# A change to a kernel

A Trainium2 kernel in raw Bass. Each change is traced through the code before it is run; then its result is given, and at the end why.

## The inputs

From the reference program:

~~~python
kernel_name = 'mk_xattn_ffn_d2_seqx_r8_34f4f8'
~~~

The reference program's inputs, by name, type and shape:

~~~text
x: float32 [64, 64, 256]
ctx_2048: float32 [64, 64, 256]
L0_xattn_w_in: float32 [192, 64]
L0_xattn_b_in: float32 [192]
L0_xattn_w_out: float32 [64, 64]
L0_xattn_b_out: float32 [64]
L0_xattn_w_ct: float32 [64, 64]
L0_xattn_b_ct: float32 [64]
L0_ffn_weight: float32 [256, 256]
L0_ffn_scale: float32 [256]
L1_xattn_Wq: float32 [64, 64]
L1_xattn_bq: float32 [64]
L1_xattn_Wk: float32 [64, 64]
L1_xattn_bk: float32 [64]
L1_xattn_Wv: float32 [64, 64]
L1_xattn_bv: float32 [64]
L1_xattn_Wo: float32 [64, 64]
L1_xattn_bo: float32 [64]
L1_ffn_w_up_q: int32 [1024, 256]
L1_ffn_w_up_scale: float32 [1024, 4]
L1_ffn_b_up: float32 [1024]
L1_ffn_w_up_lora_a: float32 [256, 16]
L1_ffn_w_up_lora_b: float32 [16, 1024]
L1_ffn_w_down_q: int32 [256, 1024]
L1_ffn_w_down_scale: float32 [256, 16]
L1_ffn_b_down: float32 [256]
L1_ffn_w_down_lora_a: float32 [1024, 16]
L1_ffn_w_down_lora_b: float32 [16, 256]
~~~

## The kernel

This version passes the check below. Parts that the changes do not touch are left out, as marked.

~~~python
import concourse.bass as bass
from concourse import mybir
from contextlib import ExitStack
BATCH = 64
CH = 64
T = 256
HEADS = 8
HD = CH // HEADS
BAND = 64
FF = 1024
RANK = 16
QBLOCK = 64
P = 128
PAIRS = BATCH // 2
HPP = 2 * HEADS
PARTS = 3
SPLIT_ROWS = PARTS * PARTS * HD
SHIFT_ROW = 96
LN_EPS = 1e-5
FFN_EPS = 1e-7
MAX_NORM = 0.99
OUTSIDE = -1.0e30
WIN = T // 2 + BAND
RING = 3
FFN_BLOCKS = 8
VALUES_AT = (3, 2)
X_CHUNKS = 4
EARLY = PAIRS // X_CHUNKS
FF0_RING = 4
FF0_LAG = (2, 2, 4)
FIRST_CHUNK, SECOND_CHUNK = 6, 16
SCORE_BANKS = 3
AHEAD = 3
V_STEP = 4 * 32 + HD + 1
MINUS_ONES = -(1.0 + 383 / 2 ** 16)
COPY_ROW = 72
def at(r, k, ring=RING):
    i, u = r
    t = u + k
    return (i + t // ring, t % ring)
def num(r, ring=RING):
    return r[0] * ring + r[1]
def active(r, ring=RING):
    return not isinstance(r[0], int) or 0 <= num(r, ring) < PAIRS
JOBS = {
    "A": [("q", AHEAD), ("heads", -1), ("v", 2), ("mix", -2), ("max0", 1)],
    "B": [("max1", 0), ("k", AHEAD), ("back", -1), ("out", -1)],
}
FIRST_FULL, LAST_FULL = 2, PAIRS - 1 - AHEAD
def job_order(layer, bank, name, pair):
    jobs = [j for j in JOBS[bank] if layer == 0 or j[0] != "mix"]
    place = [j[0] for j in jobs].index(name)
    r = at(pair, -jobs[place][1])
    if isinstance(r[0], int):
        if not active(pair):
            return None
        n = sum(0 <= q + d < PAIRS for q in range(-AHEAD, num(r)) for _, d in jobs)
        return n + sum(0 <= num(r) + d < PAIRS for _, d in jobs[:place])
    before = sum(0 <= q + d < PAIRS for q in range(-AHEAD, FIRST_FULL) for _, d in jobs)
    return num(r) * len(jobs) + (before - FIRST_FULL * len(jobs) + place)
def build(nc, a, out):
# ... lines 62 to 64 left out
    ALU = mybir.AluOpType
    ACT = mybir.ActivationFunctionType
    AX = mybir.AxisListType
# ... lines 68 to 71 left out
    with stack:
        def sb(name, shape, dt=fp32):
            return stack.enter_context(nc.sbuf_tensor(name, shape, dt))
        def sem(name):
            return stack.enter_context(nc.semaphore(name))
        X = sb("X", [P, PAIRS, T])
# ... lines 78 to 101 left out
        V = sb("V", [P, RING, 2 * 4 * V_STEP])
# ... lines 103 to 112 left out
        rcp = sb("rcp", [P, HPP, 2])
        normed = sb("normed", [P, RING, 2, 2, CH])
        mixed_in = sb("mixed_in", [P, T])
        relu_out = rot[:, 0, :]
        gated = rot[:, 1, :]
        band_raw = rot[:, :, :].rearrange("p a t -> p (a t)")[:, 0:2 * WIN]
        ff = sb("ff", [P, PAIRS, T])
        ff0_xT = [probs[:, n // 2, n % 2 * T:(n % 2 + 1) * T] for n in range(FF0_RING)]
        ff0_xn = [probs[:, 2 + n // 2, n % 2 * T:(n % 2 + 1) * T] for n in range(FF0_RING)]
        junk = probs[:, 4, :].rearrange("p (a t) -> p a t", a=2)
        xT = (Ks[:, 0:2, :, :].rearrange("p a h t -> p (a h t)").bitcast(fp32)[:, 0:4 * T * 2]
              .rearrange("p (a b t) -> p a b t", a=2, b=2))
        ffn_raw = ff[:, 0:PAIRS // 2, :].rearrange("p (n k) t -> p n (k t)", k=2).bitcast(i32)
        ffn_scaled = ff[:, PAIRS // 2:PAIRS, :].rearrange("p (n k) t -> p n (k t)", k=2)
        lora = probs[0:RANK, :, :].rearrange("p h t -> p (h t)")
        lora_in = lora[:, 0:T + FF]
        lora_out = lora[:, T + FF:2 * (T + FF)]
        hidden = [Qs[:, 0:2, :, :].rearrange("p a h t -> p (a h t)").bitcast(fp32)
                  .rearrange("p (h t) -> p h t", h=FF // P), probs]
        bank = [stack.enter_context(nc.psum_tensor(f"bank{n}", [P, 512], fp32)) for n in range(8)]
        exp_bank, pv_bank = bank[2:4], bank[4]
        score_bank = [bank[0], bank[1], bank[5]]
        job_bank = {"A": bank[6], "B": bank[7]}
        max_bank = {b: job_bank[b][0:PARTS * HPP, 0:P // 2].bitcast(bf16) for b in "AB"}
        passed = sem("passed")
        weights0_in = sem("weights0_in")
        consts_in = sem("consts_in")
        rounded = sem("rounded")
        x_in = [sem(f"x_in{c}") for c in range(X_CHUNKS)]
        lora_loaded = sem("lora_loaded")
        weights1_in = sem("weights1_in")
        rope_in = sem("rope_in")
        ffn_in = sem("ffn_in")
        ff0_in = sem("ff0_in")
        stored = sem("stored")
        cleared_q = sem("cleared_q")
        cleared_s = sem("cleared_s")
        cleared_k = sem("cleared_k")
# ... lines 151 to 163 left out
        L = []
        for l in range(2):
            L.append({n: sem(f"L{l}_{n}") for n in (
                "xn_ready", "side_in0", "side_in1", "side_in2", "A_filled", "A_read", "B_filled", "B_read", "q_high", "k_high",
                "q_mid", "k_mid", "q_parts", "k_parts", "turned", "rot_mul", "rot_sum", "q_in0", "q_in1", "q_in2", "k_in0", "k_in1", "k_in2",
                "stack_in0", "stack_in1", "stack_in2", "scored", "maxed", "max_step0", "max_step1", "max_parts0", "max_parts1", "max_in0", "max_in1", "shifted", "exped",
                "masked", "mask_step", "pv_done", "heads_out", "rcp_done", "mixed", "relued", "gated")})
# ... lines 171 to 189 left out
        SCALE = float(HD) ** -0.5
        win_of = [WIN, T]
        start_of = [lambda blk: blk * BAND, lambda blk: 0]
        STACK_IN = PARTS * 16
        HB = FF // P
        CONSTS = 2
        PREP_JOBS = {-4: range(0, 2), -3: range(2, 5), -2: range(5, 8)}
        PREP_BLOCKS = FFN_BLOCKS
        PREP_BANKS = bank[2:5]
        JOBS_A = len(JOBS["A"]) * PAIRS
        FF0_LOADS = 4
        NORM_STEPS = 6
        CHUNK = 4
        chunk_xn = [xn[:, 0, :], xn[:, 1, :], side[:, 0, :], side[:, 1, :]]
        def upper(part):
            return part.bitcast(bf16)[:, 1::2]
        def bank_of(pair, h):
            return score_bank[(HPP * pair[1] + h) % SCORE_BANKS]
        def iterations(e, body, extra=None, last=True, first=-AHEAD, loop_from=1):
            for n in range(first, loop_from * RING):
                body((n // RING, n % RING))
                if extra:
                    extra(n)
            with e.Fori(loop_from, (LAST_FULL + 1) // RING) as i:
                for u in range(RING):
                    body((i, u))
            for n in range((LAST_FULL + 1) // RING * RING, PAIRS + (1 if last else 0)):
                body((n // RING, n % RING))
                if extra:
                    extra(n)
        def ff0_steps(step, between):
            for n in range(PAIRS + max(FF0_LAG)):
                between(n)
                step((n // FF0_RING, n % FF0_RING))
        def early(n, heads=range(HPP)):
            return (n // RING, n % RING), heads
        def ff0_early(pair):
            return isinstance(pair[0], int) and num(pair, FF0_RING) < 2 * FF0_RING - FF0_LAG[0]
        def ff0_bank(pair):
            return bank[2 + (pair[1] % 2 if ff0_early(pair) else pair[1])]
        TAIL = ((PAIRS - 1) // RING, (PAIRS - 1) % RING)
        TAIL_NORM = PAIRS - CHUNK
        def wait_job(e, s, l, b, name, pair, what):
            n = job_order(l, b, name, pair)
            if n is not None:
                e.wait_ge(s[f"{b}_{what}"], n + 1)
        def wait_bank(e, s, l, b, name, pair):
            n = job_order(l, b, name, pair)
            if not (isinstance(n, int) and n == 0):
                e.wait_ge(s[f"{b}_read"], n)
        def wait_some(e, s, value):
            if not (isinstance(value, int) and value <= 0):
                e.wait_ge(s, value)
        def wait_apart(e, *waits):
            for w, v in waits:
                if v is not None and not (isinstance(v, int) and v <= 0):
                    e.wait_ge(w, v)
                    if not isinstance(v, int):
                        e.sem_inc(passed, 1)
        def job_wait(s, l, b, name, pair, what):
            n = job_order(l, b, name, pair)
            return s[f"{b}_{what}"], None if n is None else n + 1
        block = stack.enter_context(nc.Block())
        def sync_attention(e, l):
            s = L[l]
            q_stack, k_stack = Qs[:, :, :, :].tensor, Ks[:, :, :, :].tensor
            def load_side(pair):
                if not active(pair):
                    return
                if l == 0:
                    wait_apart(e, (s["gated"], num(pair) - RING + 1))
                else:
                    wait_apart(e, job_wait(s, l, "A", "v", at(pair, -RING), "filled"))
                e.dma_start(side[:, pair[1], :], ctx_dram[l][num(pair)]).then_inc(s[f"side_in{pair[1]}"], 16)
            n, slot = PARTS * HD, HPP * T
# ... lines 265 to 278 left out
            def replicate(pair):
                if not active(pair):
                    return
                u = pair[1]
                first = u * slot
                e.wait_ge(s[f"q_in{u}"], (pair[0] + 1) * PARTS * 16)
                for i in range(1, PARTS):
                    e.dma_start(Qs[i * n:(i + 1) * n, u, :, :], Qs[0:n, u, :, :]).then_inc(s[f"stack_in{u}"], 16)
                e.wait_ge(s[f"k_in{u}"], (pair[0] + 1) * PARTS * 16)
                e.dma_start(bass.AP(k_stack, first, [[row, SPLIT_ROWS], [1, slot]]),
                            bass.AP(k_stack, first + COPY_ROW * row, [[row, n], [0, PARTS], [1, slot]])
                            ).then_inc(s[f"stack_in{u}"], 16)
            def shift_rows(pair, half):
                if not active(pair):
                    return
                wait_job(e, s, l, *(("A", "max0"), ("B", "max1"))[half], pair, "read")
                e.dma_start(Qs[SHIFT_ROW:SHIFT_ROW + PARTS, pair[1], half * HEADS:(half + 1) * HEADS, :],
                            max_rows[:, half, :]).then_inc(s[f"max_in{half}"], 16)
            def load_ffn(r):
                if l == 0 and not isinstance(r[0], int) and r[1] == 0:
                    block = r[0] - 1
                    e.dma_start(ffn_raw[:, bass.ds(block, 1), :], a["ffn_q"][:, bass.ds(block, 1), :]).then_inc(ffn_in, 16)
                    e.dma_start(ffn_scaled[:, bass.ds(block, 1), :],
                                a["ffn_s"][:, bass.ds(block, 1), :]).then_inc(ffn_in, 16)
            def iteration(r):
                load_ffn(r)
                load_side(at(r, AHEAD + 1 if l else 0))
                lay_out(at(r, 2))
                shift_rows(r, 1)
                replicate(at(r, 2))
                shift_rows(at(r, 1), 0)
# ... lines 310 to 314 left out
            def load_x(c):
                e.dma_start(X[:, c * EARLY:(c + 1) * EARLY, :],
                            x_dram[:, c * EARLY:(c + 1) * EARLY, :]).then_inc(x_in[c], 16)
# ... lines 318 to 334 left out
        def tensor_attention(e, l, extra=None):
            s = L[l]
            w = att_w[l]
            WQ, WK, WV, WO = 0, 1, 2, 3
            win, start = win_of[l], start_of[l]
            def score_head(pair, h):
                if not active(pair):
                    return
                n = num(pair) * HPP + h
                if h == 0:
                    e.wait_ge(s[f"stack_in{pair[1]}"], (pair[0] + 1) * STACK_IN)
                wait_some(e, s["maxed"], n - SCORE_BANKS + 1)
                dst = bank_of(pair, h)
                if l == 0:
                    nc.tensor.matmul(dst[:, 0:2 * win], ident16[:, :], band16[:, :], start=True, stop=False)
                for blk in range(2):
                    last = nc.tensor.matmul(dst[:, blk * win:(blk + 1) * win],
                                            Qs[0:SHIFT_ROW, pair[1], h, blk * P:(blk + 1) * P],
                                            Ks[0:SHIFT_ROW, pair[1], h, start(blk):start(blk) + win],
                                            start=(l == 1), stop=(l == 1 or blk == 1))
                last.then_inc(s["scored"], 1)
            def shifted_head(pair, h):
                if not active(pair):
                    return
                n = num(pair) * HPP + h
                if h % HEADS == 0:
                    e.wait_ge(s[f"max_in{h // HEADS}"], (num(pair) + 1) * 16)
                wait_some(e, s["exped"], n - 1)
                dst = exp_bank[h % 2]
                for blk in range(2):
                    last = nc.tensor.matmul(dst[:, blk * win:(blk + 1) * win],
                                            Ks[:, pair[1], h, blk * P:(blk + 1) * P],
                                            Qs[:, pair[1], h, start(blk):start(blk) + win],
                                            start=True, stop=True)
                last.then_inc(s["shifted"], 1)
            def values_group(pair, g):
# ... lines 371 to 381 left out
                for blk in range(2):
                    for j in range(4):
                        head = 4 * g + j
                        first = (g // 2 if l else 1 - g // 2) * T + start(blk)
                        column = (blk * 4 + g) * V_STEP + 32 * j - (g % 2) * (HD + 1)
                        last = nc.tensor.matmul(dst[32 * j:32 * j + 32, first:first + win],
                                                V[:, pair[1], column:column + 32],
                                                probs[:, head % 8, blk * win:(blk + 1) * win],
# ... lines 390 to 392 left out
            def project(b, name, pair, weight, source, wait):
                if not active(pair):
                    return
                wait()
                wait_bank(e, s, l, b, name, pair)
                nc.tensor.matmul(job_bank[b][:, 0:T], w[:, weight, :], source,
                                 start=True, stop=True).then_inc(s[f"{b}_filled"], 1)
            def cross_mix(pair):
                if not active(pair):
                    return
                wait_apart(e, (s["gated"], num(pair) + 1), (s["A_read"], job_order(l, "A", "mix", pair)))
                for here, there in ((slice(0, CH), slice(CH, P)), (slice(CH, P), slice(0, CH))):
                    last = nc.tensor.matmul(job_bank["A"][there, 0:T], w[here, 4, here], gated[here, :],
                                            start=True, stop=True)
                last.then_inc(s["A_filled"], 1)
            def project_out(pair):
                if not active(pair):
                    return
                wait_apart(e, job_wait(s, l, "B", "back", pair, "read"))
                for here in (slice(0, CH), slice(CH, P)):
                    last = nc.tensor.matmul(job_bank["B"][here, 0:T], w[here, WO, here], mixed_in[here, :],
                                            start=True, stop=True)
                last.then_inc(s["B_filled"], 1)
            def project_v(pair):
                if not active(pair):
                    return
                src = side if l else xn
                wait_bank(e, s, l, "A", "v", pair)
                for blk in range(2):
                    last = nc.tensor.matmul(job_bank["A"][:, blk * P:(blk + 1) * P],
                                            src[:, pair[1], blk * P:(blk + 1) * P], w[:, WV, :],
                                            start=True, stop=True)
                last.then_inc(s["A_filled"], 1)
            def turn_max(b, pair, half):
                if not active(pair):
                    return
                wait_apart(e, (s[f"{b}_read"], job_order(l, b, f"max{half}", pair)),
                        (s[f"max_parts{half}"], num(pair) + 1))
                nc.tensor.transpose(max_bank[b],
                                    upper(row_max[:, pair[1], half, :, :].rearrange("p n h -> p (n h)")),
                                    ident16[:, :]).then_inc(s[f"{b}_filled"], 1)
            def turn_heads(pair):
                if not active(pair):
                    return
                wait_bank(e, s, l, "A", "heads", pair)
                e.wait_ge(s["heads_out"], num(pair) + 1)
                for blk in range(2):
                    for seq in range(2):
                        last = nc.tensor.transpose(job_bank["A"][:, (2 * blk + seq) * P:(2 * blk + seq + 1) * P],
                                                   heads_sb[:, seq * T + blk * P:seq * T + (blk + 1) * P],
                                                   ident[:, :])
                last.then_inc(s["A_filled"], 1)
            def turn_back(pair):
                if not active(pair):
                    return
                wait_bank(e, s, l, "B", "back", pair)
                wait_job(e, s, l, "A", "heads", pair, "read")
                for blk in range(2):
                    last = nc.tensor.transpose(job_bank["B"][:, blk * P:(blk + 1) * P],
                                               normed[:, pair[1], blk, :, :].rearrange("p a c -> p (a c)"), ident[:, :])
                last.then_inc(s["B_filled"], 1)
            tail = {0: lambda: values_group(TAIL, 3), 2: lambda: turn_heads(TAIL), 4: lambda: turn_back(TAIL),
                    5: lambda: project_out(TAIL)}
            if l == 0:
                tail[6] = lambda: cross_mix(at(TAIL, -1))
                tail[8] = lambda: cross_mix(TAIL)
            def iteration(r, heads=range(HPP)):
                p1, p2, p3, m1 = at(r, 1), at(r, 2), at(r, AHEAD), at(r, -1)
                for h in heads:
                    if h == 3:
                        turn_max("B", r, 1)
                    if h == 1:
                        project("A", "q", p3, WQ, xn[:, p3[1], :],
                                lambda: e.wait_ge(s["xn_ready"], num(p3) + 1))
                    if h == 4 + l:
                        project("B", "k", p3, WK,
                                (side if l else xn)[:, p3[1], :],
                                lambda: l and e.wait_ge(s[f"side_in{p3[1]}"], (p3[0] + 1) * 16))
                    if h == 5:
                        turn_heads(m1)
                    if h == 8:
                        turn_back(m1)
                    if h == 8:
                        project_v(p2)
                    if h == 10:
                        project_out(m1)
                    if h == 10 and l == 0:
                        cross_mix(at(r, -2))
                    if h == 12:
                        turn_max("A", p1, 0)
                    score_head(p1, h)
                    shifted_head(r, h)
                    if h % 4 == VALUES_AT[l]:
                        values_group(m1 if h < 4 else r, (h // 4 - 1) % 4)
            def run(first):
                iterations(e, iteration, extra and (lambda n: extra(e, n)), last=False, first=first)
            return iteration, run, tail
        def tensor_prepare(e, n):
            if n not in PREP_JOBS:
                return
            for job in PREP_JOBS[n]:
                wait_some(e, prep_read, job - len(PREP_BANKS) + 1)
                dst = PREP_BANKS[job % len(PREP_BANKS)]
                if job < 4:
                    blk, half = job // 2, job % 2
                    last = nc.tensor.matmul(dst[:, :], lora_in[:, blk * P:(blk + 1) * P],
                                            lora_out[:, half * 512:(half + 1) * 512], start=True, stop=True)
                else:
                    for k in range(2):
                        hb = 2 * (job - 4) + k
                        last = nc.tensor.matmul(dst[:, k * T:(k + 1) * T],
                                                lora_in[:, T + hb * P:T + (hb + 1) * P],
                                                lora_out[:, FF:FF + T], start=True, stop=True)
                last.then_inc(prep_ps, 1)
            if n == -2:
                e.wait_ge(weights1_in, 2 * 16)
                wait_some(e, prep_read, PREP_BLOCKS - 2)
                for l in range(2):
                    last = nc.tensor.matmul(PREP_BANKS[PREP_BLOCKS % 3][:, l:l + 1], att_w[l][:, 3, :],
                                            att_b[l][:, 2:3], start=True, stop=True)
                last.then_inc(prep_ps, 1)
                e.wait_ge(prep_read, PREP_BLOCKS + 2)
        @block.tensor
        def _(e):
            e.wait_ge(lora_loaded, 2 * 16)
# ... lines 518 to 521 left out
            def ff0(pair):
# ... lines 523 to 532 left out
                if active(late, FF0_RING):
                    e.wait_ge(f_xTs, n + 1)
                    wait_some(e, f_keep, n - 1 if ff0_early(late) else n - FF0_RING + 1)
                    for blk in range(2):
                        last = nc.tensor.matmul(ff0_bank(late)[:, 0:T], ff0_xT[u][:, blk * P:(blk + 1) * P],
# ... lines 538 to 543 left out
            def between(n):
                if n in tail:
                    tail[n]()
                if n == 22:
                    iteration(*early(-3))
                if n == 27:
                    iteration(*early(-2, range(0, 6)))
                if n == 34:
                    iteration(*early(-2, range(6, HPP)))
# ... lines 553 to 556 left out
            def turn_chunk(c, cu):
                for j in range(CHUNK):
                    e.wait_ge(g_xn, c * CHUNK + j + 1)
                    if j == 0:
                        wait_some(e, g_xTs, 2 * c)
                    for blk in range(2):
                        last = nc.tensor.transpose(bank[blk][:, j * P:(j + 1) * P],
                                                   chunk_xn[j][:, blk * P:(blk + 1) * P], ident[:, :])
                    last.then_inc(g_xT, 1)
            def up_chunk(c, cu, beside={}):
                e.wait_ge(g_xTs, 2 * c + 2)
                for hb in range(HB):
                    if hb in beside:
                        beside[hb]()
                    wait_some(e, g_relu, HB * c + hb - 1)
                    for blk in range(2):
                        last = nc.tensor.matmul(bank[2 + hb % 2][:, :], up_w[:, blk, hb * P:(hb + 1) * P],
                                                xT[:, cu, blk, :], start=(blk == 0), stop=(blk == 1))
                    last.then_inc(g_up, 1)
            def down_chunk(c, cu):
                e.wait_ge(g_relu, HB * c + HB)
                for j in range(CHUNK):
                    wait_some(e, g_upd, CHUNK * c + j - 1)
                    for hb in range(HB):
                        last = nc.tensor.matmul(bank[4 + j % 2][:, 0:T],
                                                hidden[cu][:, hb, j * P:(j + 1) * P], down_w[:, hb, :],
                                                start=(hb == 0), stop=(hb == HB - 1))
                    last.then_inc(g_down, 1)
# ... lines 585 to 600 left out
        def scalar_attention(e, l, extra=None):
# ... lines 602 to 604 left out
            def exp_head(pair, h):
                if not active(pair):
                    return
                n = num(pair) * HPP + h
                e.wait_ge(s["shifted"], n + 1)
                if h % 4 == 0:
                    wait_some(e, s["pv_done"], num(pair) * 4 + h // 4 - 1)
                nc.scalar.activation(probs[:, h % 8, 0:2 * win], exp_bank[h % 2][:, 0:2 * win], ACT.Exp,
                                     scale=SCALE).then_inc(s["exped"], 1)
            def high_part(bk, name, pair, parts, column):
                if not active(pair):
                    return
                u = pair[1]
                wait_some(e, s[f"{name}_in{u}"], pair[0] * PARTS * 16)
                if l == 0:
                    wait_job(e, s, l, bk, name, pair, "filled")
                    nc.scalar.activation(parts[:, u, 0, :], job_bank[bk][:, 0:T], ACT.Identity,
                                         bias=b[:, column:column + 1]).then_inc(s[f"{name}_high"], 1)
                else:
                    e.wait_ge(s["rot_sum"], num(pair) * 2 + (1 if name == "q" else 2))
                    rest = q_rest if name == "q" else k_rest
                    nc.scalar.activation(parts[:, u, 0, :], rest[:, u, :],
                                         ACT.Copy).then_inc(s[f"{name}_high"], 1)
            def turn_rows(bk, name, pair, n, column):
                if not active(pair):
                    return
                wait_job(e, s, l, bk, name, pair, "filled")
                wait_some(e, s["rot_sum"], num(pair) * 2 - 1 + n)
                half = P // 2
                for here, there in ((slice(0, half), slice(half, P)), (slice(half, P), slice(0, half))):
                    nc.scalar.activation(rot[here, 2 * n + 1, :], job_bank[bk][there, 0:T], ACT.Identity,
                                         bias=b[there, column:column + 1]).then_inc(s["turned"], 1)
            def values_out(pair):
                if not active(pair):
                    return
                wait_job(e, s, l, "A", "v", pair, "filled")
                wait_some(e, s["pv_done"], (num(pair) - RING + 1) * 4)
                wide = V[:, pair[1], :].rearrange("p (n c) -> p n c", c=V_STEP)[:, :, 0:4 * 32]
                nc.scalar.activation(wide.rearrange("p n (j c) -> p n j c", c=32)[:, :, :, 0:HD],
                                     job_bank["A"][:, 0:2 * P].rearrange("p (n j d) -> p n j d", j=4, d=HD),
                                     ACT.Copy).then_inc(s["A_read"], 1)
            def heads_out(pair):
                if not active(pair):
                    return
                e.wait_ge(s["pv_done"], num(pair) * 4 + 4)
                wait_job(e, s, l, "A", "heads", at(pair, -1), "filled")
                nc.scalar.activation(heads_sb[:, :], pv_bank[:, :],
                                     ACT.Copy).then_inc(s["heads_out"], 1)
            def max_out(bk, pair, half):
                if not active(pair):
                    return
                wait_job(e, s, l, bk, f"max{half}", pair, "filled")
                wait_some(e, s[f"max_in{half}"], num(pair) * 16)
                nc.scalar.activation(max_rows[:, half, :], max_bank[bk], ACT.Copy).then_inc(s[f"{bk}_read"], 1)
            def back_out(pair):
                if not active(pair):
                    return
                wait_job(e, s, l, "B", "back", pair, "filled")
                nc.scalar.activation(mixed_in[:, :], job_bank["B"][:, 0:T], ACT.Copy).then_inc(s["B_read"], 1)
            def relu(pair):
                if not active(pair):
                    return
                wait_job(e, s, l, "B", "out", pair, "filled")
                wait_some(e, s["gated"], num(pair))
                nc.scalar.activation(relu_out, job_bank["B"][:, 0:T], ACT.Relu,
                                     bias=out_bias[:, 0:1]).then_inc(s["B_read"], 1)
            tail = {1: lambda: heads_out(TAIL), 4: lambda: back_out(TAIL)}
            if l == 0:
                tail[6] = lambda: relu(TAIL)
            def iteration(r, heads=range(HPP)):
                p1, p2, p3, m1 = at(r, 1), at(r, 2), at(r, AHEAD), at(r, -1)
                for h in heads:
                    if h == 2 and l == 0:
                        high_part("A", "q", p3, Qp, 0)
                    if h == 2 and l == 1:
                        turn_rows("A", "q", p3, 0, 0)
                    if h == 3:
                        max_out("B", r, 1)
                    if h == VALUES_AT[l] + 1:
                        heads_out(m1)
                    if h == 4 and l == 0:
                        high_part("B", "k", p3, Kp, 1)
                    if h == 5 and l == 1:
                        turn_rows("B", "k", p3, 1, 1)
                    if h == 6 and l == 1:
                        high_part("A", "q", p3, Qp, 0)
                    if h == 8:
                        back_out(m1)
                    if h == 9 and l == 1:
                        high_part("B", "k", p3, Kp, 1)
                    if h == 8:
                        values_out(p2)
                    if h == 10 and l == 0:
                        relu(m1)
                    if h == 12:
                        max_out("A", p1, 0)
                    exp_head(r, h)
            def run(first, loop_from=1):
                iterations(e, iteration, extra and (lambda n: extra(e, n)), last=False, first=first,
                           loop_from=loop_from)
            return iteration, run, tail
        def scalar_sqrt(first, end):
            nc.scalar.activation(rstd[:, first:end], var[:, first:end], ACT.Sqrt).then_inc(ln_std, 1)
        def scalar_edges(e, n):
            if n == 1:
                e.wait_ge(ln_var, 6)
                scalar_sqrt(FIRST_CHUNK, SECOND_CHUNK)
            if n == 9:
                e.wait_ge(ln_var, 7)
                scalar_sqrt(SECOND_CHUNK, PAIRS)
            if n == TAIL_NORM + 1:
                e.wait_ge(ln_var, 8)
                scalar_sqrt(0, TAIL_NORM)
        def scalar_loads(e, n):
            if n == 2:
                e.dma_start(rope[:, :, :], a["rope"]).then_inc(rope_in, 16)
                e.dma_start(ff0_w[:, :, :], a["ff0_w"].rearrange("(b p) n -> p b n", p=P)).then_inc(ff0_in, 16)
                e.dma_start(ff0_scale[:, :], a["ff0_scale"].partition_broadcast(P)).then_inc(ff0_in, 16)
                e.dma_start(up_b[:, :], a["up_b"]).then_inc(ff0_in, 16)
                e.dma_start(down_b[:, :], a["down_b"].partition_broadcast(P)).then_inc(ff0_in, 16)
        def scalar_prepare(e, n):
            scalar_loads(e, n)
            if n == -AHEAD:
                e.wait_ge(consts_in, CONSTS * 16)
                nc.scalar.activation(ident16[:, :], ident[:, :], ACT.Copy).then_inc(rounded, 1)
# ... lines 730 to 746 left out
        def _(e):
# ... lines 748 to 762 left out
            def ff0(pair):
                n, u = num(pair, FF0_RING), pair[1]
                if active(pair, FF0_RING):
                    e.wait_ge(f_xT, n + 1)
                    wait_some(e, f_mm, n - FF0_RING + 1)
                    nc.scalar.activation(ff0_xT[u], bank[u % 2][:, 0:T], ACT.Copy).then_inc(f_xTs, 1)
                late = at(pair, -FF0_LAG[1], FF0_RING)
                n, u = num(late, FF0_RING), late[1]
# ... lines 771 to 775 left out
            def root(chunk, first, end):
                e.wait_ge(f_sq, end)
                nc.scalar.activation(tmp[:, 0, first:end], sumsq[:, first:end], ACT.Sqrt).then_inc(f_root, 1)
            def tanh(chunk, first, end):
                e.wait_ge(f_norm, chunk + 1)
                nc.scalar.activation(tmp[:, 2, first:end], tmp[:, 1, first:end], ACT.Tanh).then_inc(f_tanh, 1)
# ... lines 782 to 807 left out
            def turn_out(c, cu):
                e.wait_ge(g_xT, CHUNK * c + CHUNK)
                wait_some(e, g_up, HB * c - HB)
                for blk in range(2):
                    nc.scalar.activation(xT[:, cu, blk, :], bank[blk][:, :], ACT.Copy).then_inc(g_xTs, 1)
            def relu_chunk(c, cu, beside={}):
                wait_some(e, g_down, CHUNK * c - CHUNK)
                for hb in range(HB):
                    if hb in beside:
                        beside[hb]()
                    e.wait_ge(g_up, HB * c + hb + 1)
                    nc.scalar.activation(hidden[cu][:, hb, :], bank[2 + hb % 2][:, :], ACT.Relu,
                                         bias=up_b[:, hb:hb + 1]).then_inc(g_relu, 1)
# ... lines 821 to 831 left out
        def split_max(e, engine, s, l, pair, half):
            if not active(pair):
                return
            parts, step = row_max[:, pair[1], half, :, :], s[f"max_step{half}"]
            wait_apart(e, (s["maxed"], num(pair) * HPP + HEADS * (half + 1)))
            engine.tensor_tensor(parts[:, 1, :], parts[:, 0, :], upper(parts[:, 0, :]), ALU.subtract).then_inc(step, 1)
            wait_apart(e, (step, num(pair) + 1))
            engine.tensor_tensor(parts[:, 2, :], parts[:, 1, :], upper(parts[:, 1, :]),
                                 ALU.subtract).then_inc(s[f"max_parts{half}"], 1)
        def vector_stats(e, pair_value, signal=None):
            nc.vector.bn_stats(stats[:, pair_value, :], X[:, pair_value, :]).then_inc(signal or ln_vec, 1)
# ... lines 843 to 857 left out
        def vector_rstd(e, round_, first, end):
            e.wait_ge(ln_std, round_)
            nc.vector.reciprocal(rstd[:, first:end], rstd[:, first:end]).then_inc(ln_ready, 1)
            e.wait_ge(ln_ready, round_)
        def vector_norm(e, round_, first, end, vec, base):
            vector_var(e, first, end, vec, base)
            vector_rstd(e, round_, first, end)
        def vector_prepare(e, n):
            for c in {-3: (1,), -2: (2, 3)}.get(n, ()):
                e.wait_ge(x_in[c], 16)
                for pair in range(c * EARLY, (c + 1) * EARLY):
                    vector_stats(e, pair, x_vec)
            if n == TAIL_NORM + 1:
                vector_norm(e, 3, 0, TAIL_NORM, ln_vec, n - 1)
            if n == -2:
                vector_norm(e, 2, EARLY, PAIRS, x_vec, PAIRS + NORM_STEPS)
        def ff0_update(e, n):
            nc.vector.scalar_tensor_tensor(out=X[:, n, :], in0=ff[:, n, :], scalar=gain[:, n:n + 1],
                                           in1=X[:, n, :], op0=ALU.mult, op1=ALU.add).then_inc(f_upd, 1)
            e.wait_ge(f_upd, n + 1)
            vector_stats(e, n, ff_vec)
        def gain_norm(e, chunk, first, end):
            c = slice(first, end)
            e.wait_ge(f_root, chunk + 1)
            nc.vector.tensor_scalar(tmp[:, 1, c], tmp[:, 0, c], FFN_EPS, None, ALU.max).then_inc(f_norm, 1)
            e.wait_ge(f_norm, chunk + 1)
            nc.vector.tensor_scalar(tmp[:, 3, c], tmp[:, 1, c], FFN_EPS, None, ALU.add).then_inc(f_step, 1)
            e.wait_ge(f_step, 8 * chunk + 1)
            nc.vector.reciprocal(tmp[:, 3, c], tmp[:, 3, c]).then_inc(f_step, 1)
# ... lines 887 to 919 left out
        def vector_edges(e, n):
            if n == TAIL_NORM + 1:
                vector_norm(e, 8, 0, TAIL_NORM, ln_vec, PAIRS + 2 * NORM_STEPS + n)
        def vector_apply(pair_value, dst, signal):
            nc.vector.tensor_scalar(dst, X[:, pair_value, :], mean[:, bass.ds(pair_value, 1)],
                                    rstd[:, bass.ds(pair_value, 1)], ALU.subtract, ALU.mult).then_inc(signal, 1)
        def vector_attention(e, l, extra=None, within=None):
# ... lines 927 to 929 left out
            def apply(pair):
                if not active(pair):
                    return
                if l == 0:
                    wait_job(e, s, l, "A", "v", at(pair, -RING), "filled")
                else:
                    wait_job(e, s, l, "A", "q", at(pair, -RING), "filled")
                vector_apply(num(pair), xn[:, pair[1], :], s["xn_ready"])
            def maximum(pair, h):
                if not active(pair):
                    return
                if h % HEADS == 0:
                    wait_job(e, s, l, *(("A", "max0"), ("B", "max1"))[h // HEADS], at(pair, -RING), "filled")
                e.wait_ge(s["scored"], num(pair) * HPP + h + 1)
                nc.vector.tensor_reduce(row_max[:, pair[1], h // HEADS, 0, h % HEADS * 2:h % HEADS * 2 + 2],
                                        bank_of(pair, h)[:, 0:2 * win].rearrange("p (b k) -> p b k", b=2),
                                        AX.X, ALU.max).then_inc(s["maxed"], 1)
            def rest_of(bk, name, pair, parts, rest, column):
                if not active(pair):
                    return
                e.wait_ge(s[f"{name}_high"], num(pair) + 1)
                wait_some(e, s[f"{name}_parts"], num(pair) - RING + 1)
                nc.vector.scalar_tensor_tensor(out=rest[:, pair[1], :], in0=job_bank[bk][:, 0:T],
                                               scalar=b[:, column:column + 1], in1=parts[:, pair[1], 0, :],
                                               op0=ALU.add, op1=ALU.subtract).then_inc(s[f"{bk}_read"], 1)
            def unpack(trip):
                e.wait_ge(ffn_in, trip * 32)
                here = bass.ds(trip - 1, 1)
                nc.vector.scalar_tensor_tensor(out=ffn_scaled[:, here, :], in0=ffn_raw[:, here, :], scalar=7.5,
                                               in1=ffn_scaled[:, here, :], op0=ALU.subtract,
                                               op1=ALU.mult).then_inc(dequant, 1)
            def rotate(bk, name, pair, n, column):
                if not active(pair):
                    return
                e.wait_ge(s["turned"], num(pair) * 4 + 2 * n + 2)
                wait_some(e, s["rot_sum"], num(pair) * 2 - 1 + n)
                nc.vector.scalar_tensor_tensor(out=rot[:, 2 * n, :], in0=job_bank[bk][:, 0:T],
                                               scalar=b[:, column:column + 1], in1=rope[:, 0, :],
                                               op0=ALU.add, op1=ALU.mult).then_inc(s[f"{bk}_read"], 1)
            def normalise(pair):
                if not active(pair):
                    return
                wait_job(e, s, l, "A", "heads", pair, "filled")
                turned = (job_bank["A"][:, :].rearrange("p (n c) -> p n c", c=32)[:, :, 0:2 * (HD + 1)]
                          .rearrange("p n (i d) -> p n i d", i=2))
                nc.vector.reciprocal(rcp[:, :, :], turned[:, :, :, HD]).then_inc(s["rcp_done"], 1)
                e.wait_ge(s["rcp_done"], num(pair) + 1)
                wait_job(e, s, l, "B", "back", at(pair, -RING), "filled")
                nc.vector.tensor_tensor(
                    normed[:, pair[1], :, :, :].rearrange("p a b (j i d) -> p (a b j) i d", i=2, d=HD),
                    turned[:, :, :, 0:HD], rcp[:, :, :].unsqueeze(3).broadcast_to([P, HPP, 2, HD]),
                    ALU.mult).then_inc(s["A_read"], 1)
            def update(pair):
                if not active(pair):
                    return
                bk, last = ("A", "mix") if l == 0 else ("B", "out")
                wait_job(e, s, l, bk, last, pair, "filled")
                bias = b[:, 4:5] if l == 0 else out_bias[:, 1:2]
                nc.vector.scalar_tensor_tensor(out=X[:, num(pair), :], in0=job_bank[bk][:, 0:T], scalar=bias,
                                               in1=X[:, num(pair), :], op0=ALU.add,
                                               op1=ALU.add).then_inc(s[f"{bk}_read"], 1)
                wait_job(e, s, l, bk, last, pair, "read")
                vector_stats(e, num(pair))
            tail = {3: lambda: normalise(TAIL), 8: lambda: update(TAIL)}
            if l == 0:
                tail[6] = lambda: update(at(TAIL, -1))
            def iteration(r):
                p1, p3, m1 = at(r, 1), at(r, AHEAD), at(r, -1)
                for h in range(HPP):
                    if within and isinstance(r[0], int):
                        within(e, num(r), h)
                    if h == 5:
                        normalise(m1)
                    if h == 6:
                        apply(at(r, AHEAD + 1))
                    if h == (11, 10)[l]:
                        update(m1 if l else at(r, -2))
                    maximum(p1, h)
                    if h == 2 and l == 1:
                        rotate("A", "q", p3, 0, 0)
                    if h == 5 and l == 1:
                        rotate("B", "k", p3, 1, 1)
                    if h == 2 and l == 0:
                        rest_of("A", "q", p3, Qp, q_rest, 0)
                    if h == 4 and l == 0:
                        rest_of("B", "k", p3, Kp, k_rest, 1)
                    if l == 0 and h == 12 and r[1] == 1 and not isinstance(r[0], int):
                        unpack(r[0])
                    if l == 0 and h in (0, HEADS):
                        split_max(e, nc.vector, s, l, p1 if h else r, 1 - h // HEADS)
            def run(first, loop_from=1):
                iterations(e, iteration, extra and (lambda n: extra(e, n)), last=False, first=first,
                           loop_from=loop_from)
            return apply, iteration, run, tail
        @block.vector
        def _(e):
# ... lines 1026 to 1033 left out
            apply((0, 0))
            run(-AHEAD)
            def ff0(pair):
                n, u = num(pair, FF0_RING), pair[1]
                if active(pair, FF0_RING):
                    wait_some(e, f_xT, n - FF0_RING + 1)
                    vector_apply(n, ff0_xn[u], f_xn)
                late = at(pair, -FF0_LAG[2], FF0_RING)
                n, u = num(late, FF0_RING), late[1]
                if active(late, FF0_RING):
                    e.wait_ge(f_sq, n + 1)
                    nc.vector.tensor_copy(ff[:, n, :], ff0_bank(late)[:, 0:T]).then_inc(f_keep, 1)
# ... lines 1046 to 1074 left out
            def norm_chunk(c):
                for j in range(CHUNK):
                    wait_some(e, g_xT, (c - 1) * CHUNK + j + 1)
                    vector_apply(c * CHUNK + j, chunk_xn[j], g_xn)
            def update_chunk(c):
                for j in range(CHUNK):
                    e.wait_ge(g_down, c * CHUNK + j + 1)
                    e.wait_ge(g_bias, c * CHUNK + j + 1)
                    nc.vector.tensor_tensor(X[:, c * CHUNK + j, :], bank[4 + j % 2][:, 0:T],
                                            X[:, c * CHUNK + j, :], ALU.add).then_inc(g_upd, 1)
# ... lines 1085 to 1094 left out
        def pool_attention(e, l, extra=None):
# ... lines 1096 to 1115 left out
            def rot_sum(bk, name, pair, n, rest):
                if not active(pair):
                    return
                e.wait_ge(s["turned"], num(pair) * 4 + 2 * n + 2)
                nc.gpsimd.tensor_tensor(rot[:, 2 * n + 1, :], rot[:, 2 * n + 1, :], rope[:, 1, :],
                                        ALU.mult).then_inc(s["rot_mul"], 1)
                wait_job(e, s, l, bk, name, pair, "read")
                e.wait_ge(s["rot_mul"], num(pair) * 2 + n + 1)
                wait_some(e, s[f"{name}_parts"], num(pair) - RING + 1)
                nc.gpsimd.tensor_tensor(rest[:, pair[1], :], rot[:, 2 * n, :], rot[:, 2 * n + 1, :],
                                        ALU.add).then_inc(s["rot_sum"], 1)
# ... lines 1127 to 1132 left out
                def keep(blk, lo, width, base, sign):
                    part = probs[:, first:first + 4, blk * WIN + lo:blk * WIN + lo + width]
                    return nc.gpsimd.affine_select(out=part, in_=part, compare_op=ALU.is_ge, fill=0.0, base=base,
                                                   pattern=[[0, 4], [-sign, width]], channel_multiplier=sign)
# ... lines 1137 to 1141 left out
            def add_unpacked(trip):
                wait_apart(e, (dequant, trip))
                here = bass.ds(trip - 1, 1)
                nc.gpsimd.tensor_tensor(ffn_w[:, here, :], ffn_w[:, here, :], ffn_scaled[:, here, :],
                                        ALU.add).then_inc(ffn_ready, 1)
            def gate(pair):
                if not active(pair):
                    return
                wait_job(e, s, l, "B", "out", pair, "read")
                e.wait_ge(s[f"side_in{pair[1]}"], (pair[0] + 1) * 16)
                wait_job(e, s, l, "A", "mix", at(pair, -1), "filled")
                nc.gpsimd.tensor_tensor(gated, relu_out, side[:, pair[1], :],
                                        ALU.mult).then_inc(s["gated"], 1)
# ... lines 1155 to 1174 left out
        def pool_prepare(e, n):
            if n == PAIRS - 1:
                e.wait_ge(ff0_in, FF0_LOADS * 16)
                for blk in range(2):
                    nc.gpsimd.tensor_tensor(ff0_w[:, blk, :], ff0_w[:, blk, :], ff0_scale[:, :],
                                            ALU.mult).then_inc(ff0_scaled, 1)
        @block.gpsimd
        def _(e):
# ... lines 1183 to 1185 left out
            ones = V[:, :, :].rearrange("p a (n c) -> p (a n) c", c=V_STEP)[:, :, 0:4 * 32]
            nc.gpsimd.memset(ones.rearrange("p n (j c) -> p n j c", c=32)[:, :, :, HD:HD + 1], 1.0).then_inc(cleared_q, 1)
            pool_attention(e, 0, pool_prepare)
            e.wait_ge(rope_in, 16)
            pool_attention(e, 1)
            def add_bias(c):
                for j in range(CHUNK):
                    e.wait_ge(g_xn, c * CHUNK + j + 1)
                    nc.gpsimd.tensor_tensor(X[:, c * CHUNK + j, :], X[:, c * CHUNK + j, :], down_b[:, :],
                                            ALU.add).then_inc(g_bias, 1)
            with e.Fori(0, PAIRS // CHUNK) as c:
                add_bias(c)
def _bd(m):
    import numpy as np
    z = np.zeros_like(m)
    return np.block([[m, z], [z, m]])
def _layouts(i):
# ... lines 1203 to 1218 left out
    rope = np.tile(np.repeat(cs, HEADS, axis=0), (2, 1, 1))
# ... lines 1220 to 1223 left out
    def spread(per_sequence):
        m = per_sequence.reshape(2, HD, HEADS, *per_sequence.shape[1:])
        return m.swapaxes(0, 1).reshape(P, *per_sequence.shape[1:])
    def blocks(m):
        return m.reshape(-1, P, m.shape[1]).swapaxes(0, 1).reshape(P, FFN_BLOCKS // 2, 512)
    w0 = [spread(_bd(w).T).T if n < 2 else _bd(w) for n, w in enumerate(w0)]
    w1 = [spread(_bd(w).T).T if n < 2 else _bd(w) for n, w in enumerate(w1)]
    b0 = [spread(np.tile(b, 2)) if n < 2 else np.tile(b, 2) for n, b in enumerate(b0)]
    b1 = [spread(np.tile(b, 2)) if n < 2 else np.tile(b, 2) for n, b in enumerate(b1)]
# ... lines 1233 to 1249 left out
def kernel(**inputs):
# ... lines 1251 to 1255 left out
    for name, value in _layouts(inputs).items():
        value = np.ascontiguousarray(value)
        arrays[f"in_{name}"] = value
        aps[name] = nc.dram_tensor(f"in_{name}", value.shape, mybir.dt.from_np(value.dtype),
                                   kind="ExternalInput").ap()
    out = nc.dram_tensor("out", (BATCH, CH, T), mybir.dt.float32, kind="ExternalOutput").ap()
# ... lines 1262 to 1265 left out
~~~

## The check

Each version is built for the chip and then run in the instruction-level simulator with its race detector on. The run must end, and the outputs must be finite and agree with the reference within bounds. A version can fail by a data race, a semaphore race, a deadlock, NaN or inf, wrong values, a read of memory that it has not written, or a refusal by the build. The simulator fills memory that was never written with NaN and refuses most reads of bytes that still belong to an earlier tile. The race detector takes semaphore waits and drains, with what follows from them, as order. Queue order serves between TensorE's matmuls and transposes, except in the row-tile case below; on another engine it does not order a compute instruction's write after an earlier compute instruction's read, whatever the distance. It also counts as data races, when nothing orders them, two engines on one PSUM bank and 32-partition quadrant, reads included; two matmuls from different row tiles of one tiling mode into one bank and quadrant; and two Pool instructions in which different Q7 cores both read or both write the same 16 partitions, the cores being counted from each operand's start partition. A wait on an engine's compute instruction covers its earlier compute instructions. Most reads of SBUF or PSUM bytes last written under another tensor's name are refused, padding included.

## Change 1, to the kernel above

~~~diff
--- before.py
+++ after.py
@@ -29,7 +29,7 @@
 FF0_RING = 4
 FF0_LAG = (2, 2, 4)
 FIRST_CHUNK, SECOND_CHUNK = 6, 16
-SCORE_BANKS = 3
+SCORE_BANKS = 4
 AHEAD = 3
 V_STEP = 4 * 32 + HD + 1
 MINUS_ONES = -(1.0 + 383 / 2 ** 16)
@@ -43,7 +43,7 @@
 def active(r, ring=RING):
     return not isinstance(r[0], int) or 0 <= num(r, ring) < PAIRS
 JOBS = {
-    "A": [("q", AHEAD), ("heads", -1), ("v", 2), ("mix", -2), ("max0", 1)],
+    "A": [("q", AHEAD), ("v", 2), ("heads", -1), ("max0", 1), ("mix", -2)],
     "B": [("max1", 0), ("k", AHEAD), ("back", -1), ("out", -1)],
 }
 FIRST_FULL, LAST_FULL = 2, PAIRS - 1 - AHEAD
@@ -131,8 +131,9 @@
                   .rearrange("p (h t) -> p h t", h=FF // P), probs]
         bank = [stack.enter_context(nc.psum_tensor(f"bank{n}", [P, 512], fp32)) for n in range(8)]
         exp_bank, pv_bank = bank[2:4], bank[4]
-        score_bank = [bank[0], bank[1], bank[5]]
-        job_bank = {"A": bank[6], "B": bank[7]}
+        score_bank = [bank[0], bank[1], bank[5], bank[6]]
+        heads_bank = bank[7]
+        job_bank = {"A": heads_bank[:, 0:T], "B": heads_bank[:, T:2 * T]}
         max_bank = {b: job_bank[b][0:PARTS * HPP, 0:P // 2].bitcast(bf16) for b in "AB"}
         passed = sem("passed")
         weights0_in = sem("weights0_in")
@@ -435,10 +436,11 @@
                 if not active(pair):
                     return
                 wait_bank(e, s, l, "A", "heads", pair)
+                wait_bank(e, s, l, "B", "back", pair)
                 e.wait_ge(s["heads_out"], num(pair) + 1)
                 for blk in range(2):
                     for seq in range(2):
-                        last = nc.tensor.transpose(job_bank["A"][:, (2 * blk + seq) * P:(2 * blk + seq + 1) * P],
+                        last = nc.tensor.transpose(heads_bank[:, (2 * blk + seq) * P:(2 * blk + seq + 1) * P],
                                                    heads_sb[:, seq * T + blk * P:seq * T + (blk + 1) * P],
                                                    ident[:, :])
                 last.then_inc(s["A_filled"], 1)
@@ -468,18 +470,18 @@
                         project("B", "k", p3, WK,
                                 (side if l else xn)[:, p3[1], :],
                                 lambda: l and e.wait_ge(s[f"side_in{p3[1]}"], (p3[0] + 1) * 16))
-                    if h == 5:
+                    if h == 6:
+                        project_v(p2)
+                    if h == 8:
                         turn_heads(m1)
-                    if h == 8:
+                    if h == 11:
                         turn_back(m1)
-                    if h == 8:
-                        project_v(p2)
-                    if h == 10:
-                        project_out(m1)
-                    if h == 10 and l == 0:
-                        cross_mix(at(r, -2))
                     if h == 12:
                         turn_max("A", p1, 0)
+                    if h == 14:
+                        project_out(m1)
+                    if h == 14 and l == 0:
+                        cross_mix(at(r, -2))
                     score_head(p1, h)
                     shifted_head(r, h)
                     if h % 4 == VALUES_AT[l]:
@@ -688,16 +690,16 @@
                         turn_rows("B", "k", p3, 1, 1)
                     if h == 6 and l == 1:
                         high_part("A", "q", p3, Qp, 0)
-                    if h == 8:
+                    if h == 11:
                         back_out(m1)
                     if h == 9 and l == 1:
                         high_part("B", "k", p3, Kp, 1)
-                    if h == 8:
+                    if h == 6:
                         values_out(p2)
-                    if h == 10 and l == 0:
-                        relu(m1)
                     if h == 12:
                         max_out("A", p1, 0)
+                    if h == 14 and l == 0:
+                        relu(m1)
                     exp_head(r, h)
             def run(first, loop_from=1):
                 iterations(e, iteration, extra and (lambda n: extra(e, n)), last=False, first=first,
@@ -970,7 +972,7 @@
                 if not active(pair):
                     return
                 wait_job(e, s, l, "A", "heads", pair, "filled")
-                turned = (job_bank["A"][:, :].rearrange("p (n c) -> p n c", c=32)[:, :, 0:2 * (HD + 1)]
+                turned = (heads_bank[:, :].rearrange("p (n c) -> p n c", c=32)[:, :, 0:2 * (HD + 1)]
                           .rearrange("p n (i d) -> p n i d", i=2))
                 nc.vector.reciprocal(rcp[:, :, :], turned[:, :, :, HD]).then_inc(s["rcp_done"], 1)
                 e.wait_ge(s["rcp_done"], num(pair) + 1)
@@ -998,11 +1000,11 @@
                 for h in range(HPP):
                     if within and isinstance(r[0], int):
                         within(e, num(r), h)
-                    if h == 5:
+                    if h == 8:
                         normalise(m1)
                     if h == 6:
                         apply(at(r, AHEAD + 1))
-                    if h == (11, 10)[l]:
+                    if h == 15:
                         update(m1 if l else at(r, -2))
                     maximum(p1, h)
                     if h == 2 and l == 1:
~~~

### Trace

1. The diff in order.
- `SCORE_BANKS` goes from 3 to 4; it feeds `bank_of` and the `maxed` wait of `score_head`.
- `JOBS["A"]` becomes q, v, heads, max0, mix; it feeds `job_order`, hence every `A_filled` and `A_read` count.
- `score_bank` gains bank[6]. `heads_bank` is bank[7]. `job_bank["A"]` is its columns 0:256 and `job_bank["B"]` its columns 256:512.
- `turn_heads` gets a wait on `B_read` and writes all 512 columns of `heads_bank`.
- PE slots: v h6, heads h8, back h11, out and mix h14.
- ACT slots: `back_out` h11, `values_out` h6, `relu` h14.
- DVE: `normalise` reads `heads_bank` and moves to h8; `update` moves to h15.

2. Do four score banks keep write and read apart? `bank_of` gives (16*u + h) % 4 = h % 4, since 16 is a multiple of 4. Across ring slots u = 0, 1, 2 and back to 0 the sequence continues unbroken. Head n waits `maxed` >= n - 3, so head n-4 has been reduced before its bank is rewritten. Pair 0 h0..h3 use banks 0, 1, 5, 6 without a wait, and h4 waits `maxed` >= 1, covering bank[0]. The two stages use the same count, so this part closes.

3. Does the A order match the PE's emission? Per iteration: `project("A","q")` h1, `project_v` h6, `turn_heads` h8, `turn_max("A")` h12, `cross_mix` h14. That is the new list. For pair index r = 5 in layer 0, `job_order` gives q(8) = k, v(7) = k+1, heads(4) = k+2, max0(6) = k+3, mix(3) = k+4. B emits max1 h3, k h4 or h5, back h11, out h14, matching its list. In the tail, A emits heads(31), mix(30), mix(31), which are the remaining active jobs in order. Counts agree.

4. Can the moved slots deadlock? `turn_heads(m1)` at h8 waits for all A jobs before it, the last being v, released by `values_out` at ACT h6, and for B's k, read by DVE at h4 or h5. It also waits `heads_out`, issued on ACT at h4 or h3. `turn_back` at h11 waits for heads read, which `normalise` signals at DVE h8. `normalise` waits only for its own reciprocal and a B back of three pairs earlier besides heads. `project_out` at h14 waits for `back_out` at ACT h11. `cross_mix` of r-2 needs `gated` of r-2, whose relu ran one iteration earlier. `update` at DVE h15 needs mix from PE h14, and the next q waits for that read. No cycle appears among the printed lines.

5. Are the new operands legal? `job_bank[b]` is now a slice of a tensor; every use slices it again, up to column T = 256, which fits. `max_bank` takes 64 fp32 columns as 128 bf16 columns, inside each half. `turn_heads` ends at column 512, one bank. All printed matmuls into bank[7] have `start=True, stop=True`; nothing accumulates there, so the clearing of bits over the whole bank harms no partial sum.

6. The remaining matter is the shared bank. The A and B protocols use separate semaphores: `wait_bank` for a B job waits only on `B_read`, one for an A job only on `A_read`. Only `turn_heads` got both. The Trainium skill's page "PSUM — Partial Sum Buffer" says that a different address in the same bank and quadrant still collides between two engines, so disjoint columns do not help. What then orders a B write against an A read?

7. First trip, layer 0, r = -3, so p3 = 0. At h1 the PE issues q: it waits `xn_ready` >= 1, `job_order` is 0, so `wait_bank` emits nothing. It writes bank[7] columns 0:256 on 128 partitions and sets `A_filled` to 1. At h3 `turn_max("B", -3)` is inactive. At h4 `project("B","k",0)` runs `lambda: l and ...`, which for l = 0 waits for nothing; `job_order("B","k",0)` is 0 as max1 of pair -3 is inactive, so again no wait. `score_head(-2)` and `shifted_head(-3)` are inactive; `values_group(m1)` concerns pair -4 or r itself, neither real, though its lines are partly left out. So k writes bank[7] columns 256:512 directly behind q.

8. The other side: ACT `high_part("A","q",0)` waits `A_filled` >= 1 and then reads `job_bank["A"][:, 0:T]`, bank[7] on 128 partitions. It signals `q_high`, which the PE's k never waits for. DVE `rest_of("A","q",0)` waits `q_high`, reads the same bank and signals `A_read`. The PE's k waits for neither. ACT's read and the PE's write of bank[7], all four quadrants, are unordered in both directions: the read waits for q only, and q precedes k on the PE. That is a bank conflict. In the old layout these were bank[6] and bank[7].

9. Does a steady trip supply an order by chance? At r = 5, h3, `turn_max("B",5,1)` waits `B_read` for the previous out and `max_parts1` >= 6, from DVE's `split_max` at h0, which precedes `rest_of` at h2. The preceding `score_head` h2 waits `maxed` for a head three back, earlier than DVE's h2. `shifted_head` h2 waits `exped` of head 0, before ACT's `high_part` at h2. None covers the q reads. The transpose writes partitions 0 to 47 of bank[7], in quadrants 0 and 1, which ACT and DVE read in full. The conflict recurs there.

10. Other places, briefly. ACT's `high_part("B","k")` can likewise overlap DVE's `rest_of` on A, as reads of two engines count too. `project_v` at h6 waits `A_read` only, while DVE may still read k in the B half. `turn_max("A")` at h12 can meet ACT's `back_out` from h11, since it waits `A_read` and `max_parts0` only.

11. Weighing: counts, order of jobs, operands and score ring hold. The missing cross-waits between the halves of bank[7] leave the PE's k write for pair 0 unordered with ACT's q read, already in the first active iteration. Nothing in the order depends on timing, so a detector working from semaphores should report it whatever the schedule. The forecast is a data race by PSUM bank conflict, before any value is compared.

Verdict before the run: it fails with a data race (chance of passing: 2 in 100).

### Result

The version failed with a data race.

~~~text
PsumBankConflict: PSUM bank conflict (core 0): Activation READ(bank7) and the earlier PE WRITE(bank7) both use PSUM bank 7, partitions 0-31, and nothing orders them: the earlier instruction is PE instruction #4 and engine Activation is only synchronized with PE instructions through #3.
Prior Instruction I-723 :  PE Matmult out=[dt.float32@bank7_set+256:[[512, 128], [1, 256]]] in=[dt.float32@xn_set:[[768, 128], [1, 256]], dt.float32@att_w0_set+128:[[640, 128], [1, 128]]] start_tensor_calc=True stop_tensor_calc=True tile_size=(128, 128) tile_position=(0, 0)  update:S[L0_B_filled]++1
Current Instruction I-5789 : ACT Activation wait:S[L0_A_filled]>=1 out=[dt.bfloat16@Qp_set:[[2304, 128], [1, 256]]] in=[dt.float32@bank7_set:[[512, 128], [1, 256]], dt.float32@att_b0_set:[[5, 128], [1, 1]], 1, 0] func=ActivationFunctionType.Identity  update:S[L0_q_high]++1
~~~

## Trying a fix

Step 8 found this fault: Prior Instruction I-723, PE instruction #4, is pair 0's k write at bank7+256, updating `L0_B_filled`; I-5789 is ACT's q read, waiting only for `L0_A_filled`, hence PE through #3. Every bank[7] fill must wait for both read counts, including places in steps 9 and 10.

~~~diff
--- before.py
+++ after.py
@@ -48,8 +48,12 @@
 }
 FIRST_FULL, LAST_FULL = 2, PAIRS - 1 - AHEAD
-def job_order(layer, bank, name, pair):
+OTHER_PLACE = {"q": 0, "max1": 1, "k": 1, "v": 2, "heads": 2, "back": 3, "max0": 3, "out": 4, "mix": 4}
+def job_order(layer, bank, name, pair, other=False):
     jobs = [j for j in JOBS[bank] if layer == 0 or j[0] != "mix"]
     place = [j[0] for j in jobs].index(name)
     r = at(pair, -jobs[place][1])
+    if other:
+        jobs = [j for j in JOBS["B" if bank == "A" else "A"] if layer == 0 or j[0] != "mix"]
+        place = OTHER_PLACE[name]
     if isinstance(r[0], int):
         if not active(pair):
@@ -235,8 +239,11 @@
             if n is not None:
                 e.wait_ge(s[f"{b}_{what}"], n + 1)
+        def other_read(s, l, b, name, pair):
+            return s["B_read" if b == "A" else "A_read"], job_order(l, b, name, pair, True)
         def wait_bank(e, s, l, b, name, pair):
             n = job_order(l, b, name, pair)
             if not (isinstance(n, int) and n == 0):
                 e.wait_ge(s[f"{b}_read"], n)
+            wait_some(e, *other_read(s, l, b, name, pair))
         def wait_some(e, s, value):
             if not (isinstance(value, int) and value <= 0):
@@ -402,5 +409,6 @@
                 if not active(pair):
                     return
-                wait_apart(e, (s["gated"], num(pair) + 1), (s["A_read"], job_order(l, "A", "mix", pair)))
+                wait_apart(e, (s["gated"], num(pair) + 1), (s["A_read"], job_order(l, "A", "mix", pair)),
+                           other_read(s, l, "A", "mix", pair))
                 for here, there in ((slice(0, CH), slice(CH, P)), (slice(CH, P), slice(0, CH))):
                     last = nc.tensor.matmul(job_bank["A"][there, 0:T], w[here, 4, here], gated[here, :],
@@ -410,5 +418,5 @@
                 if not active(pair):
                     return
-                wait_apart(e, job_wait(s, l, "B", "back", pair, "read"))
+                wait_apart(e, job_wait(s, l, "B", "back", pair, "read"), other_read(s, l, "B", "out", pair))
                 for here in (slice(0, CH), slice(CH, P)):
                     last = nc.tensor.matmul(job_bank["B"][here, 0:T], w[here, WO, here], mixed_in[here, :],
@@ -429,5 +437,5 @@
                     return
                 wait_apart(e, (s[f"{b}_read"], job_order(l, b, f"max{half}", pair)),
-                        (s[f"max_parts{half}"], num(pair) + 1))
+                        (s[f"max_parts{half}"], num(pair) + 1), other_read(s, l, b, f"max{half}", pair))
                 nc.tensor.transpose(max_bank[b],
                                     upper(row_max[:, pair[1], half, :, :].rearrange("p n h -> p (n h)")),
@@ -437,5 +445,4 @@
                     return
                 wait_bank(e, s, l, "A", "heads", pair)
-                wait_bank(e, s, l, "B", "back", pair)
                 e.wait_ge(s["heads_out"], num(pair) + 1)
                 for blk in range(2):
~~~

Each fill now follows the final reads of all earlier A and B jobs in PE order, and each reader waits for its fill, so reads of different jobs are ordered too. Steady trips and the tail show no cycle. The main risk is a deadlock at n == 22 or 27: layer 1's early k jobs now stall the PE for ACT and DVE, whose early positions are left out. Extra register-valued waits may also upset the build. Chance of passing: 52 in 100.

The patched version deadlocked.

~~~text
DeadlockException: Deadlock detected!
simulate(): machine quiescent with 22 timeline(s) still parked — deadlock:
  core 0 I-12110: parked on SemWait { wait: SyncWait { sync_type: semaphore, id: 188, ant_name: Some("L1_turned"), wait_mode: sem_ge_imm, wait_value: Some(2), wait_reg: None }, receive_overhead_ns: 35 }
  core 0 I-12112: parked on DeviceAcquire { device: Engine { engine: Pool, component: WAIT_STAGE }, role: OTHER, parts: DeviceParts { mask: 65535, mode: 0 } }
  core 0 I-3321: parked on DeviceAcquire { device: Engine { engine: PE, component: WAIT_STAGE }, role: OTHER, parts: DeviceParts { mask: 65535, mode: 0 } }
  core 0 I-3321: parked on SemWait { wait: SyncWait { sync_type: semaphore, id: 179, ant_name: Some("L1_A_read"), wait_mode: sem_ge_imm, wait_value: Some(1), wait_reg: None }, receive_overhead_ns: 29 }
[cut]
~~~

### A second try, on top of the first

The bank conflict is gone, but the first patch fell short: its new wait closes a cycle in the early layer 1 work. PE instruction I-3321 waits for `L1_A_read` >= 1. `job_order` puts one A job, q of pair 0, before k of pair 0, so this is k's wait at n == 22. I-12110 waits for `L1_turned` >= 2, the two ACT instructions in `turn_rows` for that q. The message is cut and ACT's early placement left out; likely ACT gets there only after feed-forward steps that the stalled PE has yet to issue. The early A and B jobs must therefore be free to overlap in separate banks. bank[6] is unused by printed lines until head 3 of pair 0, so k of pairs 0 and 1 fits there; q of pair 2 then waits for both reads.

~~~diff
--- before.py
+++ after.py
@@ -240,5 +240,12 @@
                 e.wait_ge(s[f"{b}_{what}"], n + 1)
         def other_read(s, l, b, name, pair):
-            return s["B_read" if b == "A" else "A_read"], job_order(l, b, name, pair, True)
+            n = job_order(l, b, name, pair, True)
+            if l == 1 and isinstance(pair[0], int) and num(pair) < {"q": 2, "k": 2, "v": 1}.get(name, 0):
+                n = 0
+            return s["B_read" if b == "A" else "A_read"], n
+        def projected(l, b, pair):
+            if l == 1 and b == "B" and isinstance(pair[0], int) and num(pair) < 2:
+                return bank[6][:, 0:T]
+            return job_bank[b][:, 0:T]
         def wait_bank(e, s, l, b, name, pair):
             n = job_order(l, b, name, pair)
@@ -404,5 +411,5 @@
                 wait()
                 wait_bank(e, s, l, b, name, pair)
-                nc.tensor.matmul(job_bank[b][:, 0:T], w[:, weight, :], source,
+                nc.tensor.matmul(projected(l, b, pair), w[:, weight, :], source,
                                  start=True, stop=True).then_inc(s[f"{b}_filled"], 1)
             def cross_mix(pair):
@@ -642,5 +649,5 @@
                 half = P // 2
                 for here, there in ((slice(0, half), slice(half, P)), (slice(half, P), slice(0, half))):
-                    nc.scalar.activation(rot[here, 2 * n + 1, :], job_bank[bk][there, 0:T], ACT.Identity,
+                    nc.scalar.activation(rot[here, 2 * n + 1, :], projected(l, bk, pair)[there, :], ACT.Identity,
                                          bias=b[there, column:column + 1]).then_inc(s["turned"], 1)
             def values_out(pair):
@@ -973,5 +980,5 @@
                 e.wait_ge(s["turned"], num(pair) * 4 + 2 * n + 2)
                 wait_some(e, s["rot_sum"], num(pair) * 2 - 1 + n)
-                nc.vector.scalar_tensor_tensor(out=rot[:, 2 * n, :], in0=job_bank[bk][:, 0:T],
+                nc.vector.scalar_tensor_tensor(out=rot[:, 2 * n, :], in0=projected(l, bk, pair),
                                                scalar=b[:, column:column + 1], in1=rope[:, 0, :],
                                                op0=ALU.add, op1=ALU.mult).then_inc(s[f"{bk}_read"], 1)
~~~

Layer 1's iterations -3 and -2 regain their former waits, so the stall at n == 22 goes. q of pair 2 waits for `B_read` >= 2 before head 3 of pair 0 writes bank[6], and later bank[7] jobs keep both waits. Slicing the returned view by partitions should build. What remains is a hidden cycle from left-out ACT or DVE placement, particularly if an early ACT range takes in the moved `values_out`, or a conflict the deadlock masked. Chance of passing: 72 in 100.

The patched version passed the check.

The pass confirms that the waits and the early bank[6] slots leave no reported conflict or deadlock; it was not run on a chip. The patch cures the fault and keeps four score banks, giving up overlap between A and B jobs. With k of pairs 0 and 1 moved to bank[6], "Every bank[7] fill must wait for both read counts" no longer applies to layer 1's q of pairs 0 and 1 and v of pair 0, which need only A's. "Unused" holds for layer 1 only: layer 0's scores use bank[6]. ACT's placement stays a guess.

## Why change 1 failed

The rule is in the message and in the Trainium skill's page "PSUM — Partial Sum Buffer": the accesses of two engines to one bank and quadrant collide if they overlap in time, even at disjoint columns and reads against reads included, so something must order them. Before the change A had bank[6] and B bank[7], so separate `_read` semaphores were enough.

The second fault has its own rule. A wait on the in-order PE queue also holds back all PE work behind it. It is safe only if the engines waited for can reach their reads without that work; the early layer 1 jobs, interleaved with the feed-forward steps, did not have this.

A chip can be harmed by the first fault too: that page reports PSUM_COLLISION with status 1004 and wrong data for reads that overlap in time. Whether these two overlap in time on a chip was not measured.

The trace in hindsight. The forecast was right. Steps 7 and 8 decided it and name the reported pair. In step 6, "Only `turn_heads` got both" holds only for the waits that the diff adds: `turn_back` already waited for the read of heads on A besides `B_read`.

Step 9 is false in "waits `maxed` for a head three back": `n - SCORE_BANKS + 1` is n - 3, a count met by head n - 4, four back, as step 2 had it. Its conclusion stands, since that reduction also precedes DVE's h2.

The further overlaps of steps 9 and 10 were not reported by themselves. In the patched version the cross-bank counts order them, and the check passes. Step 4 looked for cycles in the waits of the change; the first try's deadlock came from a wait added later, so it does not contradict that step.

To carry over. When two job streams with separate semaphores are packed into one PSUM bank, check each access of one stream, read or write, against the other engines' accesses to the other half, starting with the first trip where the waits vanish; disjoint columns do not separate engines. Then check that each wait added between the streams can be met before the work queued behind it.
